# A change to a kernel

A Trainium2 kernel in raw Bass for eight cores. Each change is traced through the code before it is run; then its result is given, and at the end why.

## The inputs

From the reference program:

~~~python
kernel_name = 'mk_seq_preln_d1_jaxref_1024_7fe36c'
def setup_inputs(seed: int = 0):
    np.random.seed(seed)
    _w = jnp.asarray
    def _L0_attn_setup():
        import jax, jax.numpy as jnp
        import numpy as np
        C_EXP = 8.0
        key = jax.random.key(seed)
        k1, k2, k3, k4 = jax.random.split(key, 4)
        B, T, D = (8, 4096, 1024)
        x = jax.random.normal(k1, (B, T, D), dtype=jnp.float32)
        W_r = jax.random.normal(k2, (D, D), dtype=jnp.float32) * (1.0 / np.sqrt(D))
        W_i = jax.random.normal(k3, (D, D), dtype=jnp.float32) * (1.0 / np.sqrt(D))
        lambd = jax.random.normal(k4, (D,), dtype=jnp.float32)
        return {'x': x, 'W_r': W_r, 'W_i': W_i, 'lambd': lambd}
    _L0_attn_in = _L0_attn_setup()
    def _L0_ffn_setup():
        import jax, jax.numpy as jnp
        import numpy as np
        EPS = 1e-06
        LN_EPS = 1e-05
        def _absmean_core(W):
            gamma = jnp.mean(jnp.abs(W)) + EPS
            Ws = W / gamma
            Wq = jnp.sign(Ws) * jnp.minimum(jnp.round(jnp.abs(Ws)), 1.0)
            return (Wq, gamma)
        @jax.custom_vjp
        def absmean(W):
            return _absmean_core(W)[0]
        def _absmean_fwd(W):
            Wq, gamma = _absmean_core(W)
            return (Wq, gamma)
        def _absmean_bwd(gamma, g):
            return (g / gamma,)
        absmean.defvjp(_absmean_fwd, _absmean_bwd)
        def layernorm(x, w, b, eps=LN_EPS):
            mu = jnp.mean(x, axis=-1, keepdims=True)
            var = jnp.mean((x - mu) ** 2, axis=-1, keepdims=True)
            return (x - mu) * jax.lax.rsqrt(var + eps) * w + b
        key = jax.random.key(seed)
        k1, k2, k3 = jax.random.split(key, 3)
        d, h = (1024, 4096)
        B, T = (8, 2048)
        return {'x': jax.random.normal(k1, (B, T, d), jnp.float32), 'W_fc': jax.random.normal(k2, (h, d), jnp.float32), 'ln_w': jnp.ones((h,), jnp.float32), 'ln_b': jnp.zeros((h,), jnp.float32), 'W_proj': jax.random.normal(k3, (d, h), jnp.float32)}
    _L0_ffn_in = _L0_ffn_setup()
    _d = {
        "L0_attn_x": _L0_attn_in["x"],
        "L0_attn_W_r": _L0_attn_in["W_r"],
        "L0_attn_W_i": _L0_attn_in["W_i"],
        "L0_attn_lambd": _L0_attn_in["lambd"],
        "L0_ffn_W_fc": _L0_ffn_in["W_fc"],
        "L0_ffn_ln_w": _L0_ffn_in["ln_w"],
        "L0_ffn_ln_b": _L0_ffn_in["ln_b"],
        "L0_ffn_W_proj": _L0_ffn_in["W_proj"],
    }
    _x0 = _d["L0_attn_x"]
    _d["L0_attn_x"] = jax.random.normal(jax.random.fold_in(jax.random.key(seed), 1), (16, 2048, 1024), dtype=_x0.dtype)
    del _x0
    return _d
~~~

## The kernel

This version passes the check below.

~~~python
import numpy as np
import ml_dtypes
from contextlib import ExitStack
import concourse.bass as bass
import concourse.mybir as mybir
from concourse.bass_utils import run_bass_kernel_spmd
F32 = mybir.dt.float32
BF16 = mybir.dt.bfloat16
FP8 = mybir.dt.float8e4
I8 = mybir.dt.int8
AF = mybir.ActivationFunctionType
ALU = mybir.AluOpType
D = 1024
ND = 8
H = 4096
NH = 32
T = 512
NSUP = 8
EPS = 1e-5
QEPS = 1e-6
ENGS = ("sync", "tensor", "vector", "scalar", "gpsimd")
SEM_OF = {"tensor": "pe", "vector": "v", "scalar": "s", "gpsimd": "g"}
class Prog:
    def __init__(self, nc, es):
        self.nc = nc
        self.es = es
        self.queue = {e: [] for e in ENGS}
        self.handle = {}
        self.count = {}
        self.seen = {e: {} for e in ENGS}
        for name in SEM_OF.values():
            self.sem(name)
    def sem(self, name):
        self.handle[name] = self.es.enter_context(self.nc.semaphore(name))
        self.count[name] = 0
    def op(self, eng, fn):
        name = SEM_OF[eng]
        self.count[name] += 1
        h = self.handle[name]
        self.queue[eng].append(lambda E, fn=fn, h=h: fn(E).then_inc(h, 1))
        return (name, self.count[name])
    def quiet(self, eng, fn):
        self.queue[eng].append(fn)
    def dma(self, out, in_, name, eng="sync"):
        if name not in self.handle:
            self.sem(name)
        self.count[name] += 16
        h = self.handle[name]
        self.queue[eng].append(lambda E, o=out, i=in_, h=h: E.dma_start(o, i).then_inc(h, 16))
        return (name, self.count[name])
    def wait(self, eng, *toks):
        for tok in toks:
            if tok is None:
                continue
            name, v = tok
            assert 0 < v <= self.count[name], (name, v)
            if self.seen[eng].get(name, 0) >= v:
                continue
            self.seen[eng][name] = v
            h = self.handle[name]
            self.queue[eng].append(lambda E, h=h, v=v: E.wait_ge(h, v))
def build_nc():
    nc = bass.Bass("TRN2", target_bir_lowering=False, detect_race_conditions=True)
    es = ExitStack()
    p = Prog(nc, es)
    Xd = nc.dram_tensor("x", [NSUP, 128, ND * T], F32, kind="ExternalInput")
    WR = nc.dram_tensor("wr", [ND, 128, D], F32, kind="ExternalInput")
    WI = nc.dram_tensor("wi", [ND, 128, D], F32, kind="ExternalInput")
    WFC = nc.dram_tensor("wfc", [NH, 128, D], F32, kind="ExternalInput")
    WP = nc.dram_tensor("wp", [NH, 128, D], F32, kind="ExternalInput")
    LAM = nc.dram_tensor("lam", [128, ND], F32, kind="ExternalInput")
    LNW = nc.dram_tensor("lnw", [128, NH], F32, kind="ExternalInput")
    LNB = nc.dram_tensor("lnb", [128, NH], F32, kind="ExternalInput")
    Yd = nc.dram_tensor("y", [NSUP, 128, ND * T], F32, kind="ExternalOutput")
    sb = lambda name, shape, dt: es.enter_context(nc.sbuf_tensor(name, shape, dt))
    wr_q = sb("wr_q", [128, ND * D], BF16)
    wi_q = sb("wi_q", [128, ND * D], BF16)
    wfc_f = sb("wfc_f", [128, 8 * D], F32)
    wp_f = sb("wp_f", [128, 8 * D], F32)
    g_f = sb("g_f", [128, 8 * D], F32)
    xb = [sb("xb0", [128, ND * T], F32), sb("xb1", [128, ND * T], F32)]
    ln_f = [sb("ln0", [128, 2 * D], F32), sb("ln1", [128, 2 * D], F32)]
    t_a = sb("t_a", [128, 2 * T], F32)
    t_q = sb("t_q", [128, 2 * T], F32)
    rs_t = sb("rs_t", [128, T], F32)
    mb_t = sb("mb_t", [128, T], F32)
    r3_t = sb("r3_t", [128, 2 * T], F32)
    stx = sb("stx", [128, 2 * T], BF16)
    stq = sb("stq", [128, 2 * T], BF16)
    gsq_f = sb("gsq_f", [128, D], F32)
    tmp = sb("tmp", [128, 2 * T], F32)
    qi = sb("qi", [128, 2 * D], I8)
    ones_bf = sb("ones_bf", [128, 128], BF16)
    ones_f = sb("ones_f", [128, 128], F32)
    lam_pp = sb("lam_pp", [128, ND], F32)
    lnmc = sb("lnmc", [128, ND], F32)
    lnw_pp = sb("lnw_pp", [128, NH], F32)
    lnb_pp = sb("lnb_pp", [128, NH], F32)
    lnwb = sb("lnwb", [128, NH * 4], BF16)
    cw = sb("cw", [128, ND * 4], F32)
    cws = sb("cws", [128, ND * 2], F32)
    carry = sb("carry", [128, ND], F32)
    acc = sb("acc", [128, 2 * NH], F32)
    thr = sb("thr", [128, 4], F32)
    cst = sb("cst", [128, 2], F32)
    gp = es.enter_context(nc.psum_tensor("gp", [128, 4 * T], F32))
    yp = es.enter_context(nc.psum_tensor("yp", [128, 2 * T], F32))
    pY = [yp[:, 0:T], yp[:, T:2 * T]]
    pS = es.enter_context(nc.psum_tensor("pS", [128, T], F32))
    pQ = es.enter_context(nc.psum_tensor("pQ", [128, T], F32))
    wfc_q = wfc_f[:, :].bitcast(FP8)
    wp_q = wp_f[:, :].bitcast(FP8)
    gsq = gsq_f[:, :].bitcast(BF16)
    rs3_t = r3_t[:, 0:T]
    rm3_t = r3_t[:, T:2 * T]
    g_sb = g_f[:, :].bitcast(BF16)
    ln = [ln_f[0][:, :].bitcast(BF16), ln_f[1][:, :].bitcast(BF16)]
    ch = lambda buf, c: buf[:, c * T:(c + 1) * T]
    bank = lambda b: gp[:, b * T:(b + 1) * T]
    regions = {"F": wfc_f, "P": wp_f, "G": g_f, "X": xb[1], "A": ln_f[0], "L": ln_f[1], "Q": gsq_f, "R": r3_t}
    def place(name):
        n = int(name[1])
        return regions[name[0]][:, n * D:(n + 1) * D]
    pool_free = [[], [], [], []]
    y_free = [[], []]
    s_free = [[], []]
    x_tok = {}
    def load_x(k, c):
        x_tok[(k, c)] = p.dma(ch(xb[k % 2], c), Xd[k, :, c * T:(c + 1) * T], f"d_x{k % 2}{c}")
    def load_x_pair(k, c):
        tk = p.dma(xb[k % 2][:, c * T:(c + 2) * T], Xd[k, :, c * T:(c + 2) * T], f"d_x{k % 2}{c}")
        x_tok[(k, c)] = x_tok[(k, c + 1)] = tk
    for c in range(0, ND, 2):
        load_x_pair(0, c)
    t_lam = p.dma(lam_pp[:, :], LAM[:, :], "d_lam")
    t_lnw = p.dma(lnw_pp[:, :], LNW[:, :], "d_lnw")
    t_lnb = p.dma(lnb_pp[:, :], LNB[:, :], "d_lnb")
    wcast = {}
    p.wait("gpsimd", x_tok[(0, 2)])
    for e in range(ND):
        for key, dst, src in (("r", wr_q, WR), ("i", wi_q, WI)):
            wcast[(key, e)] = p.dma(dst[:, e * D:(e + 1) * D], src[e, :, :], f"d_w{key}{e}", "gpsimd")
    FC_PLACE = ("F0 G0 Q0 P0 F1 P1 P2 X0 F2 P3 X1 P4 F3 G1 X2 P5 "
                "F4 X3 P6 P7 F5 G2 L0 G3 F6 L1 R0 G4 F7 G5 G6 G7").split()
    fc_tile = {}
    p.wait("sync", wcast[("i", 4)])
    for h in range(NH):
        fc_tile[h] = p.dma(place(FC_PLACE[h]), WFC[h, :, :], "d_" + FC_PLACE[h])
    p.op("vector", lambda E: E.memset(cst[:, 0:1], EPS))
    p.op("vector", lambda E: E.memset(ones_bf[:, :], 1.0))
    tok_ones = p.op("vector", lambda E: E.memset(ones_f[:, :], 1.0 / 32))
    p.wait("vector", t_lnw, t_lnb)
    lnwb_v = lnwb[:, :].rearrange("p (c four) -> p c four", four=4)
    for j, src in ((0, lnw_pp), (2, lnb_pp)):
        tk = p.op("vector", lambda E, j=j, s=src: E.tensor_copy(lnwb_v[:, :, j], s[:, :]))
        p.wait("vector", tk)
        tok_lnwb = p.op("vector", lambda E, j=j, s=src: E.tensor_tensor(
            lnwb_v[:, :, j + 1], s[:, :], lnwb_v[:, :, j], ALU.subtract))
    p.wait("scalar", t_lam, tok_ones)
    tk = p.op("scalar", lambda E: E.activation(lnmc[:, :], lam_pp[:, :], AF.Exp, scale=-1.0))
    p.wait("scalar", tk)
    tk = p.op("scalar", lambda E: E.activation(lnmc[:, :], lnmc[:, :], AF.Ln, bias=1.0))
    p.wait("scalar", tk)
    tok_clam = p.op("scalar", lambda E: E.activation(lnmc[:, :], lnmc[:, :], AF.Ln, scale=8.0))
    st_use = [None, None]
    st_n = 0
    def stat_prep(k, c, x_ready, copy_on="scalar"):
        nonlocal st_n
        sl = st_n % 2
        st_n += 1
        buf = xb[k % 2]
        p.wait(copy_on, x_ready, st_use[sl])
        if copy_on == "vector":
            t1 = p.op("vector", lambda E: E.tensor_copy(ch(stx, sl), ch(buf, c)))
        else:
            t1 = p.op("scalar", lambda E: E.activation(ch(stx, sl), ch(buf, c), AF.Copy))
        p.wait("scalar", x_ready, st_use[sl])
        t2 = p.op("scalar", lambda E: E.activation(ch(stq, sl), ch(buf, c), AF.Square))
        return sl, t1, t2
    def stat_mm(prep, c, bS, bQ, free):
        sl, t1, t2 = prep
        p.wait("tensor", t1, t2, tok_ones)
        if c == 0:
            p.wait("tensor", *free[0], *free[1])
        p.quiet("tensor", lambda E: E.matmul(bS[:, :], ones_bf[:, :], ch(stx, sl), start=(c == 0), stop=(c == ND - 1)))
        st_use[sl] = p.op("tensor", lambda E: E.matmul(bQ[:, :], ones_bf[:, :], ch(stq, sl), start=(c == 0), stop=(c == ND - 1)))
        return st_use[sl]
    def rows_var(tok_stat, bS, bQ, free, n, RS, MB, old):
        p.wait("scalar", tok_stat, *old)
        p.op("scalar", lambda E: E.activation(MB[:, :], bS[:, :], AF.Copy, scale=-1.0 / n))
        ts = p.op("scalar", lambda E: E.activation(RS[:, :], bS[:, :], AF.Square, scale=1.0 / n))
        free[0] = [ts]
        p.wait("vector", tok_stat, ts)
        tv = p.op("vector", lambda E: E.scalar_tensor_tensor(RS[:, :], bQ[:, :], 1.0 / n, RS[:, :], ALU.mult, ALU.subtract))
        free[1] = [tv]
        return tv
    def rows_rs(tv, RS):
        p.wait("scalar", tv)
        tk = p.op("scalar", lambda E: E.activation(RS[:, :], RS[:, :], AF.Ln, bias=cst[:, 0:1]))
        p.wait("scalar", tk)
        return p.op("scalar", lambda E: E.activation(RS[:, :], RS[:, :], AF.Exp, scale=-0.5))
    def rows_a(tok_stat, bS, bQ, free, n, RS, MB, old):
        return rows_rs(rows_var(tok_stat, bS, bQ, free, n, RS, MB, old), RS)
    def table_for(func):
        p.quiet("scalar", lambda E: E.activation(cst[:, 1:2], cst[:, 0:1], func))
    def rows_b(tok_rs, RS, MB):
        p.wait("vector", tok_rs)
        tk = p.op("vector", lambda E: E.tensor_tensor(MB[:, :], MB[:, :], RS[:, :], ALU.mult))
        p.wait("vector", tk)
        return tk
    ln_tok = {}
    applied = []
    tmp_n = 0
    def tmp_slot():
        nonlocal tmp_n
        tmp_n += 1
        return tmp[:, (tmp_n % 2) * T:(tmp_n % 2 + 1) * T]
    def apply_ln(k, c, key):
        buf, out, tt = xb[k % 2], ln[k % 2], tmp_slot()
        p.wait("vector", x_tok[(k, c)])
        tk = p.op("vector", lambda E: E.tensor_tensor(tt, ch(buf, c), rs_t[:, :], ALU.mult))
        p.wait("vector", tk)
        tk = p.op("vector", lambda E: E.tensor_tensor(ch(out, c), tt, mb_t[:, :], ALU.add))
        ln_tok[(k, key, c)] = tk
        applied[:] = [tk]
        return tk
    mm_tok, a_tok, q_tok, l3_tok, qm_tok, e5_tok, x1_tok, scan_tok = {}, {}, {}, {}, {}, {}, {}, {}
    def gates_mm(k, e):
        q = e % 2
        p.wait("tensor", wcast[("i", e)])
        for half, wq in ((0, wr_q), (1, wi_q)):
            b = 2 * q + half
            p.wait("tensor", *pool_free[b])
            for d in range(ND):
                p.wait("tensor", ln_tok[(k, 1, d)])
                fn = lambda E, d=d, b=b, wq=wq: E.matmul(
                    bank(b), wq[:, e * D + d * 128:e * D + (d + 1) * 128], ch(ln[k % 2], d),
                    start=(d == 0), stop=(d == ND - 1))
                if half == 1 and d == ND - 1:
                    mm_tok[(k, e)] = p.op("tensor", fn)
                else:
                    p.quiet("tensor", fn)
    def gates_act_1(k, e):
        q = e % 2
        pair = gp[:, 2 * q * T:(2 * q + 2) * T]
        p.wait("scalar", mm_tok[(k, e)])
        return p.op("scalar", lambda E: E.activation(pair, pair, AF.Exp, scale=-1.0))
    def gates_act_2(k, e, tk):
        q = e % 2
        pair = gp[:, 2 * q * T:(2 * q + 2) * T]
        p.wait("scalar", tk)
        tk = p.op("scalar", lambda E: E.activation(pair, pair, AF.Ln, bias=1.0))
        p.wait("scalar", tk, tok_clam)
        if (k, e) in prev2:
            p.wait("scalar", scan_tok[prev2[(k, e)]])
        tk = p.op("scalar", lambda E: E.activation(ch(t_a, q), bank(2 * q), AF.Exp, scale=-1.0, bias=lnmc[:, e:e + 1]))
        pool_free[2 * q] = [tk]
        p.wait("scalar", tk)
        a_tok[(k, e)] = p.op("scalar", lambda E: E.activation(ch(t_a, q), ch(t_a, q), AF.Exp, scale=-1.0))
    def gates_q(k, e):
        q = e % 2
        p.wait("vector", a_tok[(k, e)])
        if (k, e) in prev2:
            p.wait("vector", x1_tok[prev2[(k, e)]])
        q_tok[(k, e)] = p.op("vector", lambda E: E.scalar_tensor_tensor(
            ch(t_q, q), ch(t_a, q), -1.0, ch(t_a, q), ALU.mult, ALU.mult))
    def gates_l3(k, e):
        q = e % 2
        p.wait("scalar", q_tok[(k, e)])
        l3_tok[(k, e)] = p.op("scalar", lambda E: E.activation(ch(t_q, q), ch(t_q, q), AF.Ln, bias=1.0))
    def gates_qm(k, e):
        q = e % 2
        p.wait("vector", l3_tok[(k, e)], mm_tok[(k, e)])
        qm_tok[(k, e)] = p.op("vector", lambda E: E.scalar_tensor_tensor(
            ch(t_q, q), ch(t_q, q), 0.5, bank(2 * q + 1), ALU.mult, ALU.subtract))
        pool_free[2 * q + 1] = [qm_tok[(k, e)]]
    def gates_e5(k, e):
        q = e % 2
        p.wait("scalar", qm_tok[(k, e)])
        e5_tok[(k, e)] = p.op("scalar", lambda E: E.activation(ch(t_q, q), ch(t_q, q), AF.Exp))
    def gates_scan(k, e):
        q = e % 2
        p.wait("vector", e5_tok[(k, e)])
        tk = p.op("vector", lambda E: E.tensor_tensor(ch(t_q, q), ch(t_q, q), ch(ln[k % 2], e), ALU.mult))
        p.wait("vector", tk)
        init = 0.0 if k % 4 == 0 else carry[:, e:e + 1]
        scan_tok[(k, e)] = p.op("vector", lambda E: E.tensor_tensor_scan(
            ch(t_q, q), ch(t_a, q), ch(t_q, q), init, ALU.mult, ALU.add))
    def gates_x1(k, e):
        q = e % 2
        buf = xb[k % 2]
        p.wait("vector", scan_tok[(k, e)])
        p.op("vector", lambda E: E.tensor_copy(carry[:, e:e + 1], t_q[:, q * T + T - 1:q * T + T]))
        x1_tok[(k, e)] = p.op("vector", lambda E: E.tensor_tensor(ch(buf, e), ch(buf, e), ch(t_q, q), ALU.add))
    order = [(k, e) for k in range(NSUP) for e in range(ND)]
    prev2 = {order[i]: order[i - 2] for i in range(2, len(order))}
    def gate_step(k, e, prep2, pe_fill=None, mid=None, copy_on="scalar"):
        gates_mm(k, e)
        if pe_fill:
            pe_fill()
        t1 = gates_act_1(k, e)
        if mid:
            mid()
        if e >= 1:
            gates_e5(k, e - 1)
        gates_act_2(k, e, t1)
        if e >= 1:
            gates_scan(k, e - 1)
        gates_q(k, e)
        if e >= 1:
            gates_x1(k, e - 1)
        if e >= 2:
            prep2[e - 2] = stat_prep(k, e - 2, x1_tok[(k, e - 2)], copy_on)
        gates_l3(k, e)
        gates_qm(k, e)
        if e >= 3:
            stat_mm(prep2[e - 3], e - 3, pS, pQ, s_free)
    def gate_tail(k, prep2, copy_on="scalar"):
        gates_e5(k, 7)
        prep2[6] = stat_prep(k, 6, x1_tok[(k, 6)], copy_on)
        gates_scan(k, 7)
        gates_x1(k, 7)
        prep2[7] = stat_prep(k, 7, x1_tok[(k, 7)], copy_on)
    def tail_stat(prep2, c):
        return stat_mm(prep2[c], c, pS, pQ, s_free)
    fc_tok, gelu_tok, gs_tok, sc_tok, st3_tok = {}, {}, {}, {}, {}
    wfc_ready = {}
    pend_tok = {}
    gsq_use = [None, None, None, None]
    gsq_first = []
    def fc_group(k, h):
        p.wait("tensor", wfc_ready.get(h) if k == 0 else None, *pool_free[h % 4])
        for d in range(ND):
            p.wait("tensor", ln_tok[(k, 2, d)])
            fn = lambda E, d=d: E.matmul(
                bank(h % 4), wfc_q[:, h * D + d * 128:h * D + (d + 1) * 128], ch(ln[k % 2], d),
                start=(d == 0), stop=(d == ND - 1))
            if d == ND - 1:
                fc_tok[(k, h)] = p.op("tensor", fn)
            else:
                p.quiet("tensor", fn)
    def gelu(k, h):
        p.wait("scalar", fc_tok[(k, h)], pend_tok.get((k - 1, ND - 1)))
        gelu_tok[(k, h)] = p.op("scalar", lambda E: E.activation(ch(g_sb, h), bank(h % 4), AF.Gelu))
        pool_free[h % 4] = [gelu_tok[(k, h)]]
    def gsquare(k, h):
        sl = h % 4
        p.wait("vector", gelu_tok[(k, h)], gsq_use[sl], *gsq_first)
        gs_tok[(k, h)] = p.op("vector", lambda E: E.tensor_tensor(ch(gsq, sl), ch(g_sb, h), ch(g_sb, h), ALU.mult))
    def stat3(k, b):
        p.wait("tensor", gs_tok[(k, 4 * b + 3)])
        if b == 0:
            p.wait("tensor", *s_free[0], *s_free[1])
        for out, src in ((pS, lambda j: ch(g_sb, 4 * b + j)), (pQ, lambda j: ch(gsq, j))):
            for j in range(4):
                fn = lambda E, out=out, j=j, m=src(j): E.matmul(
                    out[32 * j:32 * j + 32, :], ones_bf[:, 0:32], m, start=(b == 0), stop=(b == NH // 4 - 1))
                if out is pQ and j == 3:
                    tk = p.op("tensor", fn)
                else:
                    p.quiet("tensor", fn)
        for j in range(4):
            gsq_use[j] = tk
            st3_tok[(k, 4 * b + j)] = tk
    def sums3_out(k, old):
        p.wait("scalar", st3_tok[(k, NH - 1)], *old)
        ts = p.op("scalar", lambda E: E.activation(rs3_t[:, :], pS[:, :], AF.Copy))
        p.wait("vector", st3_tok[(k, NH - 1)], *old)
        tv = p.op("vector", lambda E: E.tensor_copy(rm3_t[:, :], pQ[:, :]))
        return ts, tv
    def sums3_mm(toks):
        p.wait("tensor", *toks)
        p.quiet("tensor", lambda E: E.matmul(pS[:, :], ones_f[:, :], rs3_t[:, :], start=True, stop=True))
        return p.op("tensor", lambda E: E.matmul(pQ[:, :], ones_f[:, :], rm3_t[:, :], start=True, stop=True))
    def rows3(tok):
        rs3 = rows_a(tok, pS, pQ, s_free, H, rs3_t, rm3_t, [])
        rows_b(rs3, rs3_t, rm3_t)
    def gscale(k, h):
        p.wait("vector", st3_tok[(k, h)])
        sc_tok[(k, h)] = p.op("vector", lambda E: E.tensor_scalar_mul(ch(g_sb, h), ch(g_sb, h), lnw_pp[:, h:h + 1]))
    def apply_halves(k, key):
        out = []
        for c in range(ND):
            st = {}
            def first(c=c, st=st):
                st["tt"] = tmp_slot()
                p.wait("vector", x_tok[(k, c)], *ln_first.get((k, c // 4), []))
                st["tk"] = p.op("vector", lambda E: E.tensor_tensor(st["tt"], ch(xb[k % 2], c), rs_t[:, :], ALU.mult))
            def second(c=c, st=st):
                p.wait("vector", st["tk"])
                tk = p.op("vector", lambda E: E.tensor_tensor(ch(ln[k % 2], c), st["tt"], mb_t[:, :], ALU.add))
                ln_tok[(k, key, c)] = tk
                applied[:] = [tk]
            out += [first, second]
        return out
    ln_first = {}
    PREP_AT = {0: 0, 1: 1, 3: 2, 4: 3, 6: 4, 7: 5, 9: 6, 10: 7}
    def feed(k, ln1_next, before_gelu=None, late=0):
        prep1 = {}
        rows1 = var1 = None
        fill = []
        for h in range(NH):
            if h == 0:
                table_for(AF.Gelu)
            fc_group(k, h)
            if h >= 4 and h % 4 == 0:
                stat3(k, h // 4 - 1)
            if before_gelu:
                before_gelu(h)
            gelu(k, h)
            gsquare(k, h)
            if h >= 4:
                gscale(k, h - 4)
            if ln1_next is not None:
                n = h - late
                if n in PREP_AT:
                    c = PREP_AT[n]
                    prep1[c] = stat_prep(ln1_next, c, x_tok[(ln1_next, c)])
                if n - 2 in PREP_AT:
                    c = PREP_AT[n - 2]
                    tok_st1 = stat_mm(prep1[c], c, pY[0], pY[1], y_free)
                if n == 13:
                    var1 = rows_var(tok_st1, pY[0], pY[1], y_free, D, rs_t, mb_t, applied)
                if n == 15:
                    rows1 = rows_rs(var1, rs_t)
                if n == 16:
                    rows_b(rows1, rs_t, mb_t)
                    fill = apply_halves(ln1_next, 1)
                for _ in range(-(-len(fill) // (NH - h))):
                    fill.pop(0)()
        assert not fill
    def feed_rest(k):
        stat3(k, NH // 4 - 1)
        for h in range(NH - 4, NH):
            gscale(k, h)
    y_tok, evac_tok, store_tok, cw_tok = {}, {}, {}, {}
    wp_ready = {}
    def y_part(k, d, kh0, kh1):
        b = d % 2
        if kh0 == 0:
            p.wait("tensor", *y_free[b])
            if k == 0:
                p.wait("tensor", *[wp_ready[i] for i in range(4 * d, 4 * d + 4)])
        for kh in range(kh0, kh1):
            p.wait("tensor", sc_tok[(k, kh)])
            fn = lambda E, kh=kh: E.matmul(
                pY[b][:, :], wp_q[:, (d * NH + kh) * 128:(d * NH + kh + 1) * 128], ch(g_sb, kh),
                start=(kh == 0), stop=(kh == NH - 1))
            if kh == NH - 1:
                y_tok[(k, d)] = p.op("tensor", fn)
                pend_tok[(k, d)] = y_tok[(k, d)]
            else:
                p.quiet("tensor", fn)
    def y_group(k, d):
        y_part(k, d, 0, NH)
    def evac(k, d):
        b = d % 2
        buf, tt = xb[k % 2], tmp_slot()
        p.wait("vector", y_tok[(k, d)])
        tk = p.op("vector", lambda E: E.tensor_tensor(tt, pY[b][:, :], rs3_t[:, :], ALU.mult))
        y_free[b] = [tk]
        p.wait("vector", tk, cw_tok[d])
        tk = p.op("vector", lambda E: E.scalar_tensor_tensor(tt, rm3_t[:, :], cws[:, 2 * d:2 * d + 1], tt, ALU.mult, ALU.add))
        p.wait("vector", tk)
        evac_tok[(k, d)] = p.op("vector", lambda E: E.scalar_tensor_tensor(
            ch(buf, d), tt, cws[:, 2 * d + 1:2 * d + 2], ch(buf, d), ALU.add, ALU.add))
        p.wait("sync", evac_tok[(k, d)])
        store_tok[(k, d)] = p.dma(Yd[k, :, d * T:(d + 1) * T], ch(buf, d), f"d_y{d}")
        if k + 2 < NSUP:
            if d >= 1:
                p.wait("sync", store_tok[(k, d - 1)])
                load_x(k + 2, d - 1)
            if d == ND - 1:
                p.wait("sync", store_tok[(k, d)])
                load_x(k + 2, d)
    def total_to_inv(col0, col):
        p.wait("tensor", *y_free[0], tok_ones)
        tg = p.op("tensor", lambda E: E.matmul(pY[0][:, 0:NH], ones_f[:, :], acc[:, col0:col0 + NH], start=True, stop=True))
        p.wait("vector", tg)
        tk = p.op("vector", lambda E: E.tensor_reduce(thr[:, col:col + 1], pY[0][:, 0:NH], mybir.AxisListType.X, ALU.add))
        y_free[0] = [tk]
        p.wait("vector", tk)
        tk = p.op("vector", lambda E: E.tensor_scalar(thr[:, col:col + 1], thr[:, col:col + 1], 32.0 / (H * D), QEPS, ALU.mult, ALU.add))
        p.wait("vector", tk)
        return p.op("vector", lambda E: E.reciprocal(thr[:, col + 1:col + 2], thr[:, col:col + 1]))
    def abs_act(src, tok_in, col, out):
        p.wait("scalar", tok_in)
        return p.op("scalar", lambda E: E.activation(out, src, AF.Abs, accum_out=acc[:, col:col + 1]))
    def abs_dve(src, tok_in, col):
        p.wait("vector", tok_in)
        return p.op("vector", lambda E: E.tensor_reduce(acc[:, col:col + 1], src, mybir.AxisListType.X, ALU.add,
                                                        apply_absolute_value=True))
    qi_use = [None, None]
    qi_n = 0
    def quant(eng, src, tok_in, tok_inv, col, dst, dst_free):
        nonlocal qi_n
        sl = qi_n % 2
        qi_n += 1
        q8 = qi[:, sl * D:(sl + 1) * D]
        inv = thr[:, col + 1:col + 2]
        p.wait(eng, tok_in, tok_inv, qi_use[sl])
        if eng == "vector":
            ta = p.op("vector", lambda E: E.tensor_scalar_mul(q8, src, inv))
        else:
            ta = p.op("scalar", lambda E: E.activation(q8, src, AF.Copy, scale=inv))
        p.wait("vector", ta, *dst_free)
        tb = p.op("vector", lambda E: E.tensor_scalar(dst, q8, 1.0, -1.0, ALU.min, ALU.max, saturate=False))
        qi_use[sl] = tb
        return ta, tb
    for c in range(ND):
        pr = stat_prep(0, c, x_tok[(0, c)], "vector")
        tk = stat_mm(pr, c, pY[0], pY[1], y_free)
    p.wait("scalar", t_lam, tok_ones)
    tl = p.op("scalar", lambda E: E.activation(lnmc[:, :], lam_pp[:, :], AF.Exp, scale=-1.0))
    p.wait("scalar", tl)
    tl = p.op("scalar", lambda E: E.activation(lnmc[:, :], lnmc[:, :], AF.Ln, bias=1.0))
    p.wait("scalar", tl)
    tok_clam = p.op("scalar", lambda E: E.activation(lnmc[:, :], lnmc[:, :], AF.Ln, scale=8.0))
    r1 = rows_a(tk, pY[0], pY[1], y_free, D, rs_t, mb_t, applied)
    rows_b(r1, rs_t, mb_t)
    for c in range(ND):
        apply_ln(0, c, 1)
    fc_abs = {}
    def fc_abs_dve(h):
        fc_abs[h] = abs_dve(place(FC_PLACE[h]), fc_tile[h], h)
    act_abs = []
    def fc_abs_act(h, junk):
        if len(act_abs) >= 2:
            p.wait("scalar", act_abs[-2])
        fc_abs[h] = abs_act(place(FC_PLACE[h]), fc_tile[h], h, junk)
        act_abs.append(fc_abs[h])
    DURING_GATES = {3: ((0,), (1,)), 4: ((2, 3), (4,)), 5: ((5, 6), (7,)), 6: ((8, 9), (10,)), 7: ((11, 12), (13,))}
    prep2 = {}
    for e in range(ND):
        gate_step(0, e, prep2, copy_on="vector")
        if e in DURING_GATES:
            on_dve, on_act = DURING_GATES[e]
            for h in on_dve:
                fc_abs_dve(h)
            for h in on_act:
                if not act_abs:
                    p.wait("scalar", *y_free[0], *y_free[1])
                if act_abs:
                    p.wait("scalar", act_abs[-1])
                fc_abs_act(h, yp[:, :])
    tail_stat(prep2, 5)
    gate_tail(0, prep2, "vector")
    tail_stat(prep2, 6)
    st2 = tail_stat(prep2, 7)
    p.wait("scalar", act_abs[-1])
    fc_abs_act(14, yp[:, :])
    y_free[0] = y_free[1] = [fc_abs[14]]
    v2 = rows_var(st2, pS, pQ, s_free, D, rs_t, mb_t, applied)
    r2 = rows_rs(v2, rs_t)
    rows_b(r2, rs_t, mb_t)
    for c in range(ND):
        apply_ln(0, c, 2)
    p.wait("scalar", x1_tok[(0, 7)])
    for h in range(15, 28):
        fc_abs_act(h, (t_a, t_q)[h % 2][:, :])
    p.wait("scalar", fc_abs[26], fc_abs[27])
    for h in range(28, NH):
        fc_abs_dve(h)
    p.wait("tensor", fc_abs[27], fc_abs[NH - 1])
    tok_inv_fc = total_to_inv(0, 0)
    wp_in, wp_abs = {}, {}
    p_order = [int(z[1]) for z in FC_PLACE if z[0] == "P"]
    wp_seq = [(8 + n, p_order[n % 8]) for n in range(24)] + [(i, i) for i in p_order]
    p_done = {}
    wp_next = 0
    def wp_load():
        nonlocal wp_next
        while wp_next < NH and wp_seq[wp_next][1] in p_done:
            i, s = wp_seq[wp_next]
            p.wait("sync", p_done.pop(s))
            wp_in[i] = p.dma(place(f"P{s}"), WP[i, :, :], f"d_P{s}")
            wp_next += 1
    wp_n = 0
    def wp_abs_next():
        nonlocal wp_n
        i, s = wp_seq[wp_n]
        src = place(f"P{s}")
        if i >= 8 and wp_n % 3 != 2:
            wp_abs[i] = abs_act(src, wp_in[i], NH + i, src)
        else:
            wp_abs[i] = abs_dve(src, wp_in[i], NH + i)
        p_done[s] = wp_abs[i]
        wp_n += 1
        wp_load()
    fc_a = {}
    def fc_quant(h):
        eng = "vector" if h % 4 == 3 else "scalar"
        z = FC_PLACE[h]
        fc_a[z], wfc_ready[h] = quant(eng, place(z), fc_tile[h], tok_inv_fc, 0, wfc_q[:, h * D:(h + 1) * D], [])
        if z[0] == "X":
            p.wait("sync", fc_a[z])
            load_x_pair(1, 2 * int(z[1]))
        if z[0] == "P":
            p_done[int(z[1])] = fc_a[z]
            wp_load()
    def feed0_gelu(h):
        if h < 14:
            fc_quant(4 + 2 * h)
            fc_quant(5 + 2 * h)
        if h % 4 == 0:
            p.wait("scalar", fc_a[f"G{h // 4}"])
        if h == 16:
            ln_first[(1, 0)] = [fc_a["L0"]]
            ln_first[(1, 1)] = [fc_a["L1"]]
        while wp_n < NH and wp_n in wp_in_order() and h >= 5 + 0.85 * wp_n:
            wp_abs_next()
    def wp_in_order():
        return range(wp_next)
    for h in range(4):
        fc_quant(h)
    gsq_first[:] = [fc_a["Q0"]]
    feed(0, 1, before_gelu=feed0_gelu, late=5)
    while wp_n < NH:
        wp_abs_next()
    wp_src = {i: (place(f"P{i}"), wp_in[i]) for i in range(8)}
    slot_of = {}
    rot = [f"P{s}" for s in range(2, 8)] + ["A0", "A1", "Q0"]
    used_at = {"A0": -3, "A1": -2, "Q0": -1}
    for i in range(8, NH):
        ok = [z for z in rot if z[0] != "P" or 4 * int(z[1]) > i]
        z = min(ok, key=lambda z: (used_at.get(z, int(z[1]))))
        slot_of[i] = z
        used_at[z] = 100 + i
    slot_read = {"A0": [fc_tok[(0, NH - 1)]], "A1": [fc_tok[(0, NH - 1)]]}
    wp_a = {}
    pending = list(range(8, NH))
    def wp_reload(i):
        z = slot_of[i]
        p.wait("sync", *slot_read[z])
        wp_src[i] = (place(z), p.dma(place(z), WP[i, :, :], "d_" + z))
    def slot_ready(i):
        z = slot_of[i]
        users = ([int(z[1])] if z[0] == "P" else []) + [j for j in range(8, i) if slot_of[j] == z]
        return z in slot_read and all(u in wp_a for u in users)
    def wp_reloads():
        while pending and slot_ready(pending[0]):
            wp_reload(pending.pop(0))
    def wp_quant(i):
        src, tok_in = wp_src[i]
        eng = "vector" if i % 4 == 3 else "scalar"
        wp_a[i], wp_ready[i] = quant(eng, src, tok_in, tok_inv_p[0], 2, wp_q[:, i * D:(i + 1) * D],
                                     slot_read.get(f"P{i // 4}", []) if i // 4 != i else [])
        slot_read[f"P{i}" if i < 8 else slot_of[i]] = [wp_a[i]]
        wp_reloads()
    def cw_mm(d):
        b = d % 2
        p.wait("tensor", *[wp_ready[i] for i in range(4 * d, 4 * d + 4)], tok_lnwb, *y_free[b])
        for kh in range(NH):
            fn = lambda E, kh=kh: E.matmul(
                pY[b][:, 0:4], wp_q[:, (d * NH + kh) * 128:(d * NH + kh + 1) * 128], lnwb[:, 4 * kh:4 * kh + 4],
                start=(kh == 0), stop=(kh == NH - 1))
            if kh == NH - 1:
                tk = p.op("tensor", fn)
            else:
                p.quiet("tensor", fn)
        return tk
    def cw_out(d, tk):
        b = d % 2
        p.wait("vector", tk)
        tk = p.op("vector", lambda E: E.tensor_copy(cw[:, 4 * d:4 * d + 4], pY[b][:, 0:4]))
        y_free[b] = [tk]
        p.wait("vector", tk)
        v = cw[:, 4 * d:4 * d + 4].rearrange("p (a two) -> p a two", two=2)
        cw_tok[d] = p.op("vector", lambda E: E.tensor_tensor(cws[:, 2 * d:2 * d + 2], v[:, :, 0], v[:, :, 1], ALU.add))
    tok_inv_p = []
    def weights_step(n):
        if n == 0:
            slot_read["Q0"] = [st3_tok[(0, NH - 1)]]
            wp_reloads()
        for i in range(4 * n, 4 * n + 4):
            wp_quant(i)
    def half(k, n):
        y_part(k, n // 2, n % 2 * 16, n % 2 * 16 + 16)
    def gates_with_projection(k):
        prep2 = {}
        out3 = {}
        def fill_0():
            feed_rest(k - 1)
        def mid_0():
            out3["toks"] = sums3_out(k - 1, [evac_tok[(k - 2, ND - 1)]])
        def fill_1():
            out3["mm"] = sums3_mm(out3["toks"])
            half(k - 1, 0)
        def mid_1():
            rows3(out3["mm"])
        table_for(AF.Exp)
        gate_step(k, 0, prep2, fill_0, mid_0)
        gate_step(k, 1, prep2, fill_1, mid_1)
        for e in range(2, ND):
            gate_step(k, e, prep2, lambda: half(k - 1, e - 1))
            if e in (3, 5, 7):
                evac(k - 1, (e - 3) // 2)
        half(k - 1, 7)
        return prep2
    def gates_with_weights():
        prep2 = {}
        out3 = {}
        def fill_0():
            feed_rest(0)
            p.wait("tensor", *[wp_abs[i] for i, s in wp_seq])
            tok_inv_p.append(total_to_inv(NH, 2))
        def mid_0():
            out3["toks"] = sums3_out(0, [fc_a["R0"]])
            weights_step(0)
        def fill_1():
            out3["mm"] = sums3_mm(out3["toks"])
            out3["cw"] = cw_mm(0)
        def mid_1():
            rows3(out3["mm"])
            weights_step(1)
        table_for(AF.Exp)
        gate_step(1, 0, prep2, fill_0, mid_0)
        gate_step(1, 1, prep2, fill_1, mid_1)
        cw_out(0, out3["cw"])
        for e in range(2, ND):
            def fill():
                half(0, e - 2)
                if e % 2 == 1:
                    out3["cw"] = cw_mm((e - 1) // 2)
            gate_step(1, e, prep2, fill, lambda: weights_step(e))
            if e % 2 == 1:
                cw_out((e - 1) // 2, out3["cw"])
            if e in (4, 6):
                evac(0, (e - 4) // 2)
        half(0, 6)
        half(0, 7)
        evac(0, 2)
        cw_out(4, cw_mm(4))
        return prep2
    for k in range(1, NSUP):
        prep2 = gates_with_projection(k) if k > 1 else gates_with_weights()
        tail_stat(prep2, 5)
        gate_tail(k, prep2)
        y_part(k - 1, 4, 0, 9)
        evac(k - 1, 3)
        tail_stat(prep2, 6)
        y_part(k - 1, 4, 9, 20)
        if k == 1:
            cw_out(5, cw_mm(5))
        st2 = tail_stat(prep2, 7)
        y_part(k - 1, 4, 20, NH)
        r2 = rows_a(st2, pS, pQ, s_free, D, rs_t, mb_t, applied)
        y_part(k - 1, 5, 0, 16)
        evac(k - 1, 4)
        if k == 1:
            cw_out(6, cw_mm(6))
        y_part(k - 1, 5, 16, NH)
        rows_b(r2, rs_t, mb_t)
        for c in range(5):
            apply_ln(k, c, 2)
        y_group(k - 1, 6)
        evac(k - 1, 5)
        if k == 1:
            cw_out(7, cw_mm(7))
            p.wait("vector", *slot_read["A0"], *slot_read["A1"])
            gsq_first[:] = slot_read["Q0"]
        for c in range(5, ND):
            apply_ln(k, c, 2)
        y_group(k - 1, 7)
        evac(k - 1, 6)
        evac(k - 1, 7)
        feed(k, k + 1 if k + 1 < NSUP else None)
    k = NSUP - 1
    table_for(AF.Exp)
    y_part(k, 0, 0, 16)
    feed_rest(k)
    out3 = sums3_out(k, [evac_tok[(k - 1, ND - 1)]])
    y_part(k, 0, 16, NH)
    rows3(sums3_mm(out3))
    for d in range(1, ND):
        y_group(k, d)
        evac(k, d - 1)
    evac(k, ND - 1)
    for d in range(ND):
        p.wait("sync", store_tok[(NSUP - 1, d)])
    with nc.Block() as blk:
        @blk.sync
        def _(E):
            for f in p.queue["sync"]:
                f(E)
        @blk.tensor
        def _(E):
            for f in p.queue["tensor"]:
                f(E)
        @blk.vector
        def _(E):
            for f in p.queue["vector"]:
                f(E)
        @blk.scalar
        def _(E):
            for f in p.queue["scalar"]:
                f(E)
        @blk.gpsimd
        def _(E):
            for f in p.queue["gpsimd"]:
                f(E)
    es.close()
    return nc
_NC_CACHE = None
def kernel(L0_attn_x, L0_attn_W_r, L0_attn_W_i, L0_attn_lambd,
           L0_ffn_W_fc, L0_ffn_ln_w, L0_ffn_ln_b, L0_ffn_W_proj):
    global _NC_CACHE
    f32 = lambda a: np.asarray(a, dtype=np.float32)
    x = f32(L0_attn_x).reshape(16, 4, T, ND, 128).transpose(0, 1, 4, 3, 2)
    x = np.ascontiguousarray(x).reshape(16 * 4, 128, ND * T)
    tiles = lambda w, m, c: np.ascontiguousarray(
        f32(w).reshape(m, 128, c, 128).transpose(0, 3, 2, 1))
    wr = tiles(L0_attn_W_r, ND, ND).reshape(ND, 128, D)
    wi = tiles(L0_attn_W_i, ND, ND).reshape(ND, 128, D)
    wfc = tiles(L0_ffn_W_fc, NH, ND).reshape(NH, 128, D)
    wp = tiles(L0_ffn_W_proj, ND, NH).reshape(ND, 128, 4, 8, 128).transpose(0, 2, 1, 3, 4)
    wp = np.ascontiguousarray(wp).reshape(NH, 128, D)
    lam = np.ascontiguousarray(f32(L0_attn_lambd).reshape(ND, 128).T)
    lnw = np.ascontiguousarray(f32(L0_ffn_ln_w).reshape(NH, 128).T)
    lnb = np.ascontiguousarray(f32(L0_ffn_ln_b).reshape(NH, 128).T)
    if _NC_CACHE is None:
        _NC_CACHE = build_nc()
    nc = _NC_CACHE
    in_maps = []
    for c in range(8):
        in_maps.append({
            "x": np.ascontiguousarray(x[NSUP * c:NSUP * (c + 1)]),
            "wr": wr, "wi": wi, "wfc": wfc, "wp": wp,
            "lam": lam, "lnw": lnw, "lnb": lnb,
        })
    res = run_bass_kernel_spmd(nc, in_maps, core_ids=list(range(8)))
    y = np.concatenate([np.asarray(res.results[c]["y"]) for c in range(8)], axis=0)
    y = y.reshape(16, 4, 128, ND, T).transpose(0, 1, 4, 3, 2).reshape(16, 4 * T, D)
    return np.ascontiguousarray(y, dtype=np.float32)
~~~

## The check

Each version is built for the chip and then run in the instruction-level simulator with its race detector on. The run must end, and the outputs must be finite and agree with the reference within bounds. A version can fail by a data race, a semaphore race, a deadlock, NaN or inf, wrong values, a read of memory that it has not written, or a refusal by the build. The simulator fills memory that was never written with NaN and refuses most reads of bytes that still belong to an earlier tile.

## Change 1, to the kernel above

~~~diff
--- before.py
+++ after.py
@@ -185,6 +185,29 @@
         p.quiet("tensor", lambda E: E.matmul(bS[:, :], ones_bf[:, :], ch(stx, sl), start=(c == 0), stop=(c == ND - 1)))
         st_use[sl] = p.op("tensor", lambda E: E.matmul(bQ[:, :], ones_bf[:, :], ch(stq, sl), start=(c == 0), stop=(c == ND - 1)))
         return st_use[sl]
+    def stat_pair(preps, c, buf, free):
+        p.wait("tensor", *preps[c][1:], *preps[c + 1][1:], tok_ones)
+        if c == 0:
+            p.wait("tensor", *free[0])
+        for first, src in ((0, stx), (64, stq)):
+            for j in range(2):
+                sl = preps[c + j][0]
+                fn = lambda E, first=first, src=src, j=j, sl=sl: E.matmul(
+                    buf[first + 32 * j:first + 32 * j + 32, :], ones_bf[:, 0:32], ch(src, sl),
+                    start=(c == 0), stop=(c == ND - 2))
+                if first and j:
+                    tk = p.op("tensor", fn)
+                else:
+                    p.quiet("tensor", fn)
+        st_use[0] = st_use[1] = tk
+        return tk
+    def sums_out(tok_stat, buf, dst, old):
+        p.wait("scalar", tok_stat, *old)
+        return p.op("scalar", lambda E: E.activation(dst[:, :], buf[:, :], AF.Copy))
+    def sums_mm(tok, src, bS, bQ, free):
+        p.wait("tensor", tok, *free[1])
+        p.quiet("tensor", lambda E: E.matmul(bS[:, :], ones_f[0:64, :], src[0:64, :], start=True, stop=True))
+        return p.op("tensor", lambda E: E.matmul(bQ[:, :], ones_f[64:128, :], src[64:128, :], start=True, stop=True))
     def rows_var(tok_stat, bS, bQ, free, n, RS, MB, old):
         p.wait("scalar", tok_stat, *old)
         p.op("scalar", lambda E: E.activation(MB[:, :], bS[:, :], AF.Copy, scale=-1.0 / n))
@@ -298,6 +321,8 @@
         gates_mm(k, e)
         if pe_fill:
             pe_fill()
+        if e in (4, 6):
+            stat_pair(prep2, e - 4, pS, s_free)
         t1 = gates_act_1(k, e)
         if mid:
             mid()
@@ -313,16 +338,12 @@
             prep2[e - 2] = stat_prep(k, e - 2, x1_tok[(k, e - 2)], copy_on)
         gates_l3(k, e)
         gates_qm(k, e)
-        if e >= 3:
-            stat_mm(prep2[e - 3], e - 3, pS, pQ, s_free)
     def gate_tail(k, prep2, copy_on="scalar"):
         gates_e5(k, 7)
         prep2[6] = stat_prep(k, 6, x1_tok[(k, 6)], copy_on)
         gates_scan(k, 7)
         gates_x1(k, 7)
         prep2[7] = stat_prep(k, 7, x1_tok[(k, 7)], copy_on)
-    def tail_stat(prep2, c):
-        return stat_mm(prep2[c], c, pS, pQ, s_free)
     fc_tok, gelu_tok, gs_tok, sc_tok, st3_tok = {}, {}, {}, {}, {}
     wfc_ready = {}
     pend_tok = {}
@@ -351,27 +372,20 @@
         p.wait("tensor", gs_tok[(k, 4 * b + 3)])
         if b == 0:
             p.wait("tensor", *s_free[0], *s_free[1])
-        for out, src in ((pS, lambda j: ch(g_sb, 4 * b + j)), (pQ, lambda j: ch(gsq, j))):
-            for j in range(4):
-                fn = lambda E, out=out, j=j, m=src(j): E.matmul(
-                    out[32 * j:32 * j + 32, :], ones_bf[:, 0:32], m, start=(b == 0), stop=(b == NH // 4 - 1))
-                if out is pQ and j == 3:
-                    tk = p.op("tensor", fn)
-                else:
-                    p.quiet("tensor", fn)
+        for n in (0, 2):
+            for first, src in ((0, lambda j: ch(g_sb, 4 * b + j)), (64, lambda j: ch(gsq, j))):
+                for j in (n, n + 1):
+                    at = first + 32 * (j - n)
+                    fn = lambda E, at=at, j=j, m=src(j): E.matmul(
+                        pS[at:at + 32, :], ones_bf[:, 0:32], m,
+                        start=(b == 0 and j < 2), stop=(b == NH // 4 - 1 and j >= 2))
+                    if first and j == 3:
+                        tk = p.op("tensor", fn)
+                    else:
+                        p.quiet("tensor", fn)
         for j in range(4):
             gsq_use[j] = tk
             st3_tok[(k, 4 * b + j)] = tk
-    def sums3_out(k, old):
-        p.wait("scalar", st3_tok[(k, NH - 1)], *old)
-        ts = p.op("scalar", lambda E: E.activation(rs3_t[:, :], pS[:, :], AF.Copy))
-        p.wait("vector", st3_tok[(k, NH - 1)], *old)
-        tv = p.op("vector", lambda E: E.tensor_copy(rm3_t[:, :], pQ[:, :]))
-        return ts, tv
-    def sums3_mm(toks):
-        p.wait("tensor", *toks)
-        p.quiet("tensor", lambda E: E.matmul(pS[:, :], ones_f[:, :], rs3_t[:, :], start=True, stop=True))
-        return p.op("tensor", lambda E: E.matmul(pQ[:, :], ones_f[:, :], rm3_t[:, :], start=True, stop=True))
     def rows3(tok):
         rs3 = rows_a(tok, pS, pQ, s_free, H, rs3_t, rm3_t, [])
         rows_b(rs3, rs3_t, rm3_t)
@@ -394,10 +408,9 @@
             out += [first, second]
         return out
     ln_first = {}
-    PREP_AT = {0: 0, 1: 1, 3: 2, 4: 3, 6: 4, 7: 5, 9: 6, 10: 7}
     def feed(k, ln1_next, before_gelu=None, late=0):
         prep1 = {}
-        rows1 = var1 = None
+        rows1 = None
         fill = []
         for h in range(NH):
             if h == 0:
@@ -413,21 +426,24 @@
                 gscale(k, h - 4)
             if ln1_next is not None:
                 n = h - late
-                if n in PREP_AT:
-                    c = PREP_AT[n]
-                    prep1[c] = stat_prep(ln1_next, c, x_tok[(ln1_next, c)])
-                if n - 2 in PREP_AT:
-                    c = PREP_AT[n - 2]
-                    tok_st1 = stat_mm(prep1[c], c, pY[0], pY[1], y_free)
+                if n in (2, 4, 6, 8):
+                    tok_st1 = stat_pair(prep1, n - 2, pY[0], y_free)
+                if 0 <= n < ND:
+                    prep1[n] = stat_prep(ln1_next, n, x_tok[(ln1_next, n)])
+                if n == 9:
+                    rows1 = sums_out(tok_st1, pY[0], rs_t, applied)
+                if n == 10:
+                    rows1 = sums_mm(rows1, rs_t, pY[0], pY[1], y_free)
+                if n == 11:
+                    rows1 = rows_var(rows1, pY[0], pY[1], y_free, D, rs_t, mb_t, applied)
                 if n == 13:
-                    var1 = rows_var(tok_st1, pY[0], pY[1], y_free, D, rs_t, mb_t, applied)
-                if n == 15:
-                    rows1 = rows_rs(var1, rs_t)
-                if n == 16:
+                    rows1 = rows_rs(rows1, rs_t)
+                if n == 14:
                     rows_b(rows1, rs_t, mb_t)
                     fill = apply_halves(ln1_next, 1)
-                for _ in range(-(-len(fill) // (NH - h))):
-                    fill.pop(0)()
+                if n > 14 and fill:
+                    for _ in range(-(-len(fill) // (NH - 1 - h))):
+                        fill.pop(0)()
         assert not fill
     def feed_rest(k):
         stat3(k, NH // 4 - 1)
@@ -543,10 +559,10 @@
                 if act_abs:
                     p.wait("scalar", act_abs[-1])
                 fc_abs_act(h, yp[:, :])
-    tail_stat(prep2, 5)
+    stat_pair(prep2, 4, pS, s_free)
     gate_tail(0, prep2, "vector")
-    tail_stat(prep2, 6)
-    st2 = tail_stat(prep2, 7)
+    st2 = sums_out(stat_pair(prep2, 6, pS, s_free), pS, rs_t, applied)
+    st2 = sums_mm(st2, rs_t, pS, pQ, s_free)
     p.wait("scalar", act_abs[-1])
     fc_abs_act(14, yp[:, :])
     y_free[0] = y_free[1] = [fc_abs[14]]
@@ -647,26 +663,28 @@
                                      slot_read.get(f"P{i // 4}", []) if i // 4 != i else [])
         slot_read[f"P{i}" if i < 8 else slot_of[i]] = [wp_a[i]]
         wp_reloads()
-    def cw_mm(d):
-        b = d % 2
-        p.wait("tensor", *[wp_ready[i] for i in range(4 * d, 4 * d + 4)], tok_lnwb, *y_free[b])
-        for kh in range(NH):
-            fn = lambda E, kh=kh: E.matmul(
-                pY[b][:, 0:4], wp_q[:, (d * NH + kh) * 128:(d * NH + kh + 1) * 128], lnwb[:, 4 * kh:4 * kh + 4],
-                start=(kh == 0), stop=(kh == NH - 1))
-            if kh == NH - 1:
-                tk = p.op("tensor", fn)
-            else:
-                p.quiet("tensor", fn)
+    def cw_mm(*ds):
+        p.wait("tensor", *s_free[1])
+        for d in ds:
+            p.wait("tensor", *[wp_ready[i] for i in range(4 * d, 4 * d + 4)], tok_lnwb)
+            for kh in range(NH):
+                fn = lambda E, d=d, kh=kh: E.matmul(
+                    pQ[:, 4 * d:4 * d + 4], wp_q[:, (d * NH + kh) * 128:(d * NH + kh + 1) * 128], lnwb[:, 4 * kh:4 * kh + 4],
+                    start=(kh == 0), stop=(kh == NH - 1))
+                if kh == NH - 1:
+                    tk = p.op("tensor", fn)
+                else:
+                    p.quiet("tensor", fn)
         return tk
-    def cw_out(d, tk):
-        b = d % 2
+    def cw_out(tk, d0, d1):
         p.wait("vector", tk)
-        tk = p.op("vector", lambda E: E.tensor_copy(cw[:, 4 * d:4 * d + 4], pY[b][:, 0:4]))
-        y_free[b] = [tk]
+        tk = p.op("vector", lambda E: E.tensor_copy(cw[:, 4 * d0:4 * d1], pQ[:, 4 * d0:4 * d1]))
+        s_free[1] = [tk]
         p.wait("vector", tk)
-        v = cw[:, 4 * d:4 * d + 4].rearrange("p (a two) -> p a two", two=2)
-        cw_tok[d] = p.op("vector", lambda E: E.tensor_tensor(cws[:, 2 * d:2 * d + 2], v[:, :, 0], v[:, :, 1], ALU.add))
+        v = cw[:, 4 * d0:4 * d1].rearrange("p (a two) -> p a two", two=2)
+        tk = p.op("vector", lambda E: E.tensor_tensor(cws[:, 2 * d0:2 * d1], v[:, :, 0], v[:, :, 1], ALU.add))
+        for d in range(d0, d1):
+            cw_tok[d] = tk
     tok_inv_p = []
     def weights_step(n):
         if n == 0:
@@ -682,9 +700,9 @@
         def fill_0():
             feed_rest(k - 1)
         def mid_0():
-            out3["toks"] = sums3_out(k - 1, [evac_tok[(k - 2, ND - 1)]])
+            out3["toks"] = sums_out(st3_tok[(k - 1, NH - 1)], pS, rs3_t, [evac_tok[(k - 2, ND - 1)]])
         def fill_1():
-            out3["mm"] = sums3_mm(out3["toks"])
+            out3["mm"] = sums_mm(out3["toks"], rs3_t, pS, pQ, s_free)
             half(k - 1, 0)
         def mid_1():
             rows3(out3["mm"])
@@ -697,6 +715,7 @@
                 evac(k - 1, (e - 3) // 2)
         half(k - 1, 7)
         return prep2
+    CW_AT = {3: (0, 1), 5: (1, 4)}
     def gates_with_weights():
         prep2 = {}
         out3 = {}
@@ -705,50 +724,44 @@
             p.wait("tensor", *[wp_abs[i] for i, s in wp_seq])
             tok_inv_p.append(total_to_inv(NH, 2))
         def mid_0():
-            out3["toks"] = sums3_out(0, [fc_a["R0"]])
+            out3["toks"] = sums_out(st3_tok[(0, NH - 1)], pS, rs3_t, [fc_a["R0"]])
             weights_step(0)
         def fill_1():
-            out3["mm"] = sums3_mm(out3["toks"])
-            out3["cw"] = cw_mm(0)
+            out3["mm"] = sums_mm(out3["toks"], rs3_t, pS, pQ, s_free)
         def mid_1():
             rows3(out3["mm"])
             weights_step(1)
         table_for(AF.Exp)
         gate_step(1, 0, prep2, fill_0, mid_0)
         gate_step(1, 1, prep2, fill_1, mid_1)
-        cw_out(0, out3["cw"])
         for e in range(2, ND):
             def fill():
                 half(0, e - 2)
-                if e % 2 == 1:
-                    out3["cw"] = cw_mm((e - 1) // 2)
+                if e in CW_AT:
+                    out3["cw"] = cw_mm(*range(*CW_AT[e]))
             gate_step(1, e, prep2, fill, lambda: weights_step(e))
-            if e % 2 == 1:
-                cw_out((e - 1) // 2, out3["cw"])
+            if e in CW_AT:
+                cw_out(out3["cw"], *CW_AT[e])
             if e in (4, 6):
                 evac(0, (e - 4) // 2)
         half(0, 6)
         half(0, 7)
         evac(0, 2)
-        cw_out(4, cw_mm(4))
+        cw_out(cw_mm(4, 5, 6, 7), 4, 8)
         return prep2
     for k in range(1, NSUP):
         prep2 = gates_with_projection(k) if k > 1 else gates_with_weights()
-        tail_stat(prep2, 5)
+        stat_pair(prep2, 4, pS, s_free)
         gate_tail(k, prep2)
         y_part(k - 1, 4, 0, 9)
         evac(k - 1, 3)
-        tail_stat(prep2, 6)
-        y_part(k - 1, 4, 9, 20)
-        if k == 1:
-            cw_out(5, cw_mm(5))
-        st2 = tail_stat(prep2, 7)
-        y_part(k - 1, 4, 20, NH)
+        y_part(k - 1, 4, 9, 26)
+        st2 = sums_out(stat_pair(prep2, 6, pS, s_free), pS, rs_t, applied)
+        y_part(k - 1, 4, 26, NH)
+        st2 = sums_mm(st2, rs_t, pS, pQ, s_free)
         r2 = rows_a(st2, pS, pQ, s_free, D, rs_t, mb_t, applied)
         y_part(k - 1, 5, 0, 16)
         evac(k - 1, 4)
-        if k == 1:
-            cw_out(6, cw_mm(6))
         y_part(k - 1, 5, 16, NH)
         rows_b(r2, rs_t, mb_t)
         for c in range(5):
@@ -756,7 +769,6 @@
         y_group(k - 1, 6)
         evac(k - 1, 5)
         if k == 1:
-            cw_out(7, cw_mm(7))
             p.wait("vector", *slot_read["A0"], *slot_read["A1"])
             gsq_first[:] = slot_read["Q0"]
         for c in range(5, ND):
@@ -769,9 +781,9 @@
     table_for(AF.Exp)
     y_part(k, 0, 0, 16)
     feed_rest(k)
-    out3 = sums3_out(k, [evac_tok[(k - 1, ND - 1)]])
+    out3 = sums_out(st3_tok[(k, NH - 1)], pS, rs3_t, [evac_tok[(k - 1, ND - 1)]])
     y_part(k, 0, 16, NH)
-    rows3(sums3_mm(out3))
+    rows3(sums_mm(out3, rs3_t, pS, pQ, s_free))
     for d in range(1, ND):
         y_group(k, d)
         evac(k, d - 1)
~~~

### Trace

1. The diff in order.
 - New `stat_pair`: M=32 matmuls into four quadrants of one bank (`pS` or `pY[0]`); sets both `st_use` slots.
 - New `sums_out` (ScalarE copies the bank to SBUF) and `sums_mm` (two K=64 fp32 matmuls into `bS`, `bQ`).
 - `gate_step`: pairs at e=4 and 6; `stat_mm` at e>=3 and `tail_stat` go.
 - `stat3`: all sums in `pS`, two passes per quadrant; `sums3_out` and `sums3_mm` go.
 - `feed`: new schedule, new fill count.
 - k=0 tail uses pair, out, mm.
 - `cw_mm`/`cw_out`: several d at once, in `pQ[:, 0:32]`, guarded by `s_free[1]`; new `CW_AT`.
 - Main loop and last block follow.

2. `stat_pair` values. For `first` 0 and 64, j=0,1, the outputs are partitions 0, 32, 64, 96. Each quadrant gets `start=(c == 0)` and then c=2,4,6. Could one quadrant's start erase another's sum? The Trainium skill's PSUM page measures the cleared region as the bank times the quadrants written, so the four groups are independent. Quadrants 0 and 1 hold even and odd chunk sums of x, and 2 and 3 those of x squared, each replicated on 32 rows.

3. `sums_mm` values. `ones_f` is 1/32. Over rows 0..63: 32·S0/32 + 32·S1/32 = S0+S1, broadcast to 128 rows. Rows 64..127 give the squares. Lhs and rhs both start at partition 64 for the second matmul, a legal row tile, and the two write different banks (`pS`/`pQ` or `pY[0]`/`pY[1]`), so row tiles do not share a bank. `ones_f` is covered by `tok_ones`, already waited on TensorE.

4. Slots of `stx`/`stq`. In gates: prep 0 at e=2, prep 1 at e=3, the pair at e=4 emitted before prep 2, prep 3 at e=5, the pair at e=6 before prep 4, prep 5 at e=7, then `stat_pair(prep2, 4, ...)` before `gate_tail` makes preps 6 and 7. Two consecutive preps take both slots, and the next prep waits the pair's token through `st_use`. In `feed` the pair at n=2,4,6,8 precedes prep n. Is there a cycle? The pair at e=4 needs prep 1, which hangs on `x1_tok[(k,1)]` from step 3, not on later TensorE work. None.

5. `pS` ordering. `stat_pair` waits only `free[0]`. Who reads `pS`? ScalarE in `rows_var` (the Copy, then `ts`, ScalarE being strict FIFO) and in `sums_out`. VectorE no longer reads `pS`. At k>=1, rows3 at e=1 sets `s_free[0]`, and the pair at e=4 waits it. `sums_mm` overwrites `pS` after the `sums_out` token. `stat3` at b=0 waits both lists. Closed.

6. `pQ` ordering at k=1. `sums_mm` in fill_1 waits `s_free[1]` from the k=0 rows. rows3 sets `s_free[1]` to its VectorE read. `cw_mm(0)` at e=3 waits that; `cw_out` replaces it with its copy; e=5 and the final call wait in turn; `sums_mm(st2, ..., pQ, s_free)` waits the last copy. Within one call d=1,2,3 each begin with start, which clears bits of the whole bank. Does d=2 damage d=1? Only bits are cleared, data stays, and d=1 is already complete. It is not lost.

7. `cw` availability. At e=5 `wp_ready[4..15]` is needed; `weights_step` has run through n=4, so 0..19 exist. The last call needs 16..31, set by n=7 before it. `cw_tok`: evac(0,0) at e=4 after e=3; evac(0,1) at e=6 and evac(0,2), evac(0,3) after e=5; evac(0,4) onward after the final `cw_out`. The widened rearrange gives 2·(d1−d0) pairs, summed into `cws[:, 2*d0:2*d1]`, the same layout as per d.

8. `stat3`. Pass n=0 writes j=0,1 with start at b=0; pass n=2 adds j=2,3 to the same quadrants without start. The last emitted is `first`=64, j=3, carrying the token, and matmuls complete in program order, so `gsq_use` covers all reads. All four quadrants are written before `sums_out`.

9. SBUF rows. `rs_t` is written by `sums_out` after `applied`, the last VectorE apply; TensorE reads it; `rows_var` rewrites it on ScalarE only after waiting the `sums_mm` token. `rm3_t` lost its own VectorE wait on `old`. Who now guards it? `rows_var` writes it on ScalarE with `old=[]`, but ScalarE already waited `evac_tok[(k-2, 7)]` (or `fc_a["R0"]`, R0 covering all 1024 columns) in `sums_out`. The last read of `rm3_t` precedes that evac token on VectorE with a wait between. Closed.

10. `feed` with late=5. Prep c comes at h=5+c. `x_tok[(1,6)]` arises at `fc_quant(17)`, h=6, needed at h=11; X1 (index 10) at h=3, needed at h=7; X2 (14) at h=5, needed at h=9. `ln_first` is set at h=16; the first fill runs at h=20. The divisor is NH−1−h: 11 at h=20, 1 at h=30, so all is popped there; at h=31 `fill` is empty and the guard skips a division by zero. With late=0 the run is h=15..30. The assert holds.

11. `pY` in `feed`. The pair waits `y_free[0]` (evac d=6, or the k=0 reduce); `sums_mm` waits `y_free[1]` (evac d=7, or `fc_abs[14]`). `rows_var` then sets both, which `total_to_inv` and `y_part` wait. `cw` no longer enters these banks, so its removed `y_free` updates leave no reader uncovered.

12. Deadlock at k=1. TensorE carries half(0,6), half(0,7), `cw_mm(4..7)`, then the pair for 4. half(0,6) waits evac(0,1), emitted after step 6; quantisation through 31 is queued on ScalarE and VectorE before `gate_tail` and hangs on DMAs whose slots are released by earlier reads. Prep 6 waits the pair; nothing before the pair waits prep 6. No cycle.

13. Forecast. No fault survives. The riskiest new access is the shared `pQ` between the `cw` columns and the row sums, closed by `s_free[1] = [tk]` in `cw_out` with `p.wait("tensor", tok, *free[1])`. A residual doubt is the builder's treatment of K=64 fp32 tiles at partition 64. A pass is expected.

Verdict before the run: it passes the check (chance of passing: 86 in 100).

### Result

The version passed the check. It also gave the right result on a Trainium2 chip.

## Why change 1 passed

A near version failed with a data race:

~~~text
RaceCondition: Single-core race (core 0)
WRITE(stq) without proper synchronization with prior op READ(stq) which is PE instruction #99, but this WRITE is only synchronized with PE instructions through #96.
Prior Instruction I-573 :  PE Matmult out=[dt.float32@pS_set+32768:[[512, 32], [1, 512]]] in=[dt.bfloat16@stq_set:[[1024, 128], [1, 512]], dt.bfloat16@ones_bf_set:[[128, 128], [1, 32]]] start_tensor_calc=True stop_tensor_calc=False tile_size=(128, 32) tile_position=(0, 64) 
Current Instruction I-10281 : ACT Activation out=[dt.bfloat16@stq_set:[[1024, 128], [1, 512]]] in=[dt.float32@xb0_set+1024:[[4096, 128], [1, 512]], 0, 1, 0] func=ActivationFunctionType.Square  update:S[s]++1
~~~

From that version to this one:

~~~diff
--- before.py
+++ after.py
@@ -322,4 +322,6 @@
         if pe_fill:
             pe_fill()
+        if e in (4, 6):
+            stat_pair(prep2, e - 4, pS, s_free)
         t1 = gates_act_1(k, e)
         if mid:
@@ -337,6 +339,4 @@
         gates_l3(k, e)
         gates_qm(k, e)
-        if e in (4, 6):
-            stat_pair(prep2, e - 4, pS, s_free)
     def gate_tail(k, prep2, copy_on="scalar"):
         gates_e5(k, 7)
@@ -665,6 +665,5 @@
         wp_reloads()
     def cw_mm(*ds):
-        if ds[0] == 0:
-            p.wait("tensor", *s_free[1])
+        p.wait("tensor", *s_free[1])
         for d in ds:
             p.wait("tensor", *[wp_ready[i] for i in range(4 * d, 4 * d + 4)], tok_lnwb)
@@ -717,4 +716,5 @@
         half(k - 1, 7)
         return prep2
+    CW_AT = {3: (0, 1), 5: (1, 4)}
     def gates_with_weights():
         prep2 = {}
@@ -738,7 +738,9 @@
             def fill():
                 half(0, e - 2)
-                out3["cw"] = cw_mm(e - 2)
+                if e in CW_AT:
+                    out3["cw"] = cw_mm(*range(*CW_AT[e]))
             gate_step(1, e, prep2, fill, lambda: weights_step(e))
-            cw_out(out3["cw"], e - 2, e - 1)
+            if e in CW_AT:
+                cw_out(out3["cw"], *CW_AT[e])
             if e in (4, 6):
                 evac(0, (e - 4) // 2)
@@ -746,5 +748,5 @@
         half(0, 7)
         evac(0, 2)
-        cw_out(cw_mm(6, 7), 6, 8)
+        cw_out(cw_mm(4, 5, 6, 7), 4, 8)
         return prep2
     for k in range(1, NSUP):
~~~

The easiest place to break is the two-slot staging in `stx` and `stq`. `stat_pair` now reads both slots at once, and only its `st_use[0] = st_use[1] = tk` tells later preps when those reads end. `stat_prep` waits on whatever `st_use[sl]` holds when it is emitted, so the pair must be emitted before the next prep of either slot. In the passing version, `if e in (4, 6): stat_pair(prep2, e - 4, pS, s_free)` follows `pe_fill()` and precedes `prep2[e - 2] = stat_prep(...)`. The square of chunk 2 therefore waits for the pair.

In the near version those lines stood after `gates_qm(k, e)`. At e=4, prep 2 took slot 0 with an older token, and the pair over chunks 0 and 1 came later. The message names this pair. The reader is the matmul from `stq_set` at tile position (0, 64) with start true, which is j=0 of the pair at c=0. The writer is the ACT Square from `xb0_set+1024`, which is chunk 2. The rule comes from the code's token bookkeeping; the message shows the missing wait.

The new shared bank `pQ` is kept in order by `s_free[1] = [tk]` in `cw_out`, and by the waits on `s_free[1]` in `cw_mm` and `sums_mm`.

The trace in hindsight. The forecast was right. Step 4 decided it: it placed the e=4 pair before prep 2 and the e=6 pair before prep 4, and tied later preps to the pair through `st_use`, the very order whose loss made the near version race. One detail there is false: "`x1_tok[(k,1)]` from step 3". `gates_x1(k, e - 1)` makes that token in gate step 2; prep 1 is made in step 3. The no-cycle finding stands. In step 5, "VectorE no longer reads `pS`" is misleading: VectorE did not read `pS` before the change either, and the ordering found there stands. Step 12 asserted, without tracing them, that the DMA slots are released by earlier reads. The pass and the correct chip result settle that run's deadlock doubt and the doubt in step 13 about K=64 fp32 tiles at partition 64.

To carry over. When single reads of a rotating buffer are merged into one read of several slots, check that the merged read is emitted, and its token stored, before the next writer of any of those slots looks the token up.
